# A change to a kernel

A Trainium2 kernel in raw Bass. Each change is traced through the code before it is run; then its result is given, and at the end why.

## The inputs

From the reference program:

~~~python
kernel_name = 'mk_flamingo_gated_d2_seqx_r4_3c956f'
~~~

The reference program's inputs, by name, type and shape:

~~~text
x: float32 [4, 512, 512]
ctx_1024: float32 [4, 512, 256]
g_xattn: float32 [2]
g_ffn: float32 [2]
L0_xattn_in_proj_w: float32 [512, 256]
L0_xattn_conv_w: float32 [512, 4]
L0_xattn_conv_b: float32 [512]
L0_xattn_x_proj_w: float32 [48, 512]
L0_xattn_dt_proj_w: float32 [512, 16]
L0_xattn_dt_proj_b: float32 [512]
L0_xattn_A_log: float32 [512, 16]
L0_xattn_D: float32 [512]
L0_ffn_gate_w: float32 [2048, 512]
L0_ffn_gate_b: float32 [2048]
L0_ffn_val_w: float32 [2048, 512]
L0_ffn_val_b: float32 [2048]
L0_ffn_out_w: float32 [512, 2048]
L0_ffn_out_b: float32 [512]
L1_xattn_Wq: float32 [512, 2048]
L1_xattn_Wk: float32 [256, 2048]
L1_xattn_Wv: float32 [256, 2048]
L1_xattn_Wo: float32 [2048, 512]
L1_xattn_gq: float32 [128]
L1_xattn_gk: float32 [128]
L1_ffn_gate_up_proj: float32 [4, 512, 1024]
L1_ffn_down_proj: float32 [4, 512, 512]
~~~

## The kernel

This version passes the check below. Parts that the changes do not touch are left out, as marked.

~~~python
import concourse.bass as bass
from concourse import mybir
from contextlib import ExitStack
F32 = mybir.dt.float32
BF16 = mybir.dt.bfloat16
FP8 = mybir.dt.float8e4
ALU = mybir.AluOpType
ACT = mybir.ActivationFunctionType
AXX = mybir.AxisListType.X
NB, L, DX, DC = 4, 512, 512, 256
NS = 16
HID = 2048
NH, HD = 16, 128
GH = 4
NJ = NB * NH
NE, IE = 4, 512
MAGIC = 12582912.0
EPS = 1e-5
NKS = 3
NWO = 4
NW = 3
UW = 27744
SEMS = """
p_set c_act c_dve q_abs q_sum q_mm q_thr q_rnd q_put q_raw q_part q_row
m_ip m_xp m_dt m_s m_yt m_xs m_u m_xd m_re m_ex m_ln m_da m_z m_ac m_w m_dl m_h0 m_c m_hn m_g m_x m_rv m_rs
f_t f_g f_v f_ht f_o f_x f_th f_hc f_rv f_rs f_hn f_q f_sc f_ob f_pad f_p f_h f_hq f_y
x_rv x_rs x_hn x_t x_c
k_k k_v k_n k_kc k_sq k_vc k_nv k_p k_t k_tc
a_s a_q a_nq a_pt a_o a_w a_mx a_m a_nqv a_rc a_x a_qc a_qs a_e a_ptc a_oc a_rq a_pd
e_xt e_g e_u e_d e_xc e_s e_rv e_rs e_hn e_it e_y
dve_own act_own
d_w0 d_w1 d_w2 d_ipw d_dtw d_const d_small d_c0 d_cr d_x0 d_x1 d_cb d_raw d_rows d_brow d_bcw d_bc0 d_bc1
d_st0 d_st1 d_st2 d_st3 d_kw d_vw d_ks0 d_ks1 d_ks2 d_rk
d_kt0 d_kt1 d_v0 d_v1 d_rb0 d_rb1 d_wq0 d_wq1 d_wo0 d_wo1 d_wo2 d_wo3
d_x3 d_gu0 d_gu1 d_gu2 d_gu3 d_dn0 d_dn1 d_dn2 d_dn3 d_ex0 d_ex1 d_out0 d_out1
""".split()
class Chain:
    def __init__(self, sem):
        self.sem, self.n = sem, 0
    def up(self):
        self.n += 1
        return self.sem, 1
    def now(self):
        return self.sem, self.n
QUANT = []
# ... lines 46 to 49 left out
MAMBA = [("conv", t) for t in range(4)] + [("silu", 0), ("xp", 0), ("dt", 0), ("exp", 0), ("one", 0)]
# ... lines 51 to 54 left out
    def entry(t):
        return [("e", t, 0), ("e", t, 1), ("o", t, 0), ("e", t, 2)]
# ... lines 57 to 68 left out
FFN = ffn_order()
XT = [("st", t) for t in range(4)] + [("hn", t) for t in range(4)] + [("xt", t) for t in range(4)]
LBANK = {}
# ... lines 72 to 76 left out
    for kind, t, k in FFN:
# ... lines 78 to 88 left out
KV = []
for q in range(4):
    for b in range(NB):
        KV += [(b, q, "k", i) for i in range(4)] + [(b, q, "v", 0)] + ([(NB - 1, q - 1, "r", 0)] if q and b == 0 else [])
        KV += [(b, q, "v", 1), (b, q, "n", 0), (b, q, "v", 2), (b, q, "nv", 0), (b, q, "v", 3)]
KV += [(NB - 1, 3, "r", 0)]
KBANK = {}
for x in KV:
    if x[2] != "nv":
        KBANK[x] = len(KBANK) % 3
ATTN = [x for j in range(2) for x in [("q", j, k) for k in range(4)] + [("nq", j, 0)][:1 - j]]
for j in range(NJ + 1):
    for t in range(4):
        ATTN += [("s", j, t)] if j < NJ else []
        ATTN += [("nq", j + 1, 0)] if j + 1 < NJ and t == 0 else [("q", j + 2, t - 1)] if j + 2 < NJ and t else []
    if j > 1 and j % GH == 1:
        ATTN += [("w", j // GH - 1, t) for t in range(4)]
    if j:
        ATTN += [("t", j - 1, t) for t in range(4)]
    if j < NJ:
        ATTN += [("ex", j, t) for t in range(4)] + [("rc", j, k) for k in range(5)]
    if j + 2 < NJ:
        ATTN += [("q", j + 2, 3)]
    if j:
        ATTN += [("mix", j - 1, 0)]
ATTN += [("w", NJ // GH - 1, t) for t in range(4)]
ABANK = {}
for x in ATTN:
    if x[0] in ("s", "t", "mix", "w"):
        ABANK[x] = len(ABANK) % 3
for x in ATTN:
    if x[0] in ("q", "nq"):
        ABANK[x] = 3
def expert_cols(ex):
    return [(cs, m) for cs in ((slice(0, 384), slice(384, 512)) if ex == 0 else (slice(0, 512),)) for m in range(4)]
EXP = [("ln", 0, 0)] + [("turn", 0, b) for b in range(3)]
for ex in range(NE):
    EXP += [("gu", ex, i) for i in range(len(expert_cols(ex)))] + [("next", ex, 0)] + [("dn", ex, b) for b in range(NB)]
ENGINES = ("PE", "DVE", "ACT", "POOL", "SP", "DMA", "SUM")
def mamba(b):
    out = []
    def part(name, does, *needs):
        bank = [LBANK[x] for x in [(b, *name)] if x in LBANK]
        out.append(("M", does, [(b, *n) if isinstance(n[0], str) else n for n in needs], (b, *name), bank, bank))
    for kind, i in MAMBA:
        if kind == "conv":
            part((kind, i), [("PE", 1.75), ("ACT", 0.6), ("DVE", 2.9)], *([(b - 1, "yt", 3)] if b else []))
        elif kind in ("silu", "xp", "dt", "exp", "one"):
# ... lines 137 to 158 left out
def forward(b):
    out = []
    def part(name, does, *needs, take=(), free=()):
        out.append(("F", does, [(b, *n) if isinstance(n[0], str) else n for n in needs], (b, *name), [LBANK[(b, *x)] for x in take], [LBANK[(b, *x)] for x in free]))
    for kind, t, k in FFN:
# ... lines 164 to 188 left out
    for kind, t in XT:
# ... lines 190 to 196 left out
def weights():
    out = []
    for kind, w, c in QUANT:
        if kind == "abs":
            out.append(("Q", [("DMA", 5.0), ("ACT", 2.0)], [(0, "put", w - 1, c)] if w else [], (0, kind, w, c), [], []))
        elif kind == "put":
            out.append(("Q", ([] if c else [("DVE", 0.2), ("PE", 0.2)]) + [("DVE", 2.6 if c else 3.3), ("ACT", 2.0)], [(0, "abs", w, 3)], (0, kind, w, c), [], []))
        else:
            out.append(("Q", [("ACT", 1.1), ("DVE", 2.4)] if c < 2 else [("DVE", 1.2)], [(0, "bias", 0, c - 1) if c else (0, "put", 1, 0)], (0, kind, w, c), [], []))
    return out
def keys():
    out, at = [], {x: n for n, x in enumerate(KV)}
    for n, x in enumerate(KV):
        b, q, kind, i = x
        bank = KBANK.get(x)
        does = {"k": [("PE", 1.75), ("ACT", 1.2)], "v": [("PE", 1.75), ("ACT", 0.6)], "n": [("PE", 3.7)], "nv": [("ACT", 0.25), ("POOL", 3.0)],
                "r": [("PE", 0.2), ("ACT", 0.3)] + ([("DMA", 8.0)] if q == 3 else [])}[kind]
        needs = {"nv": [("K", at.get((b, q, "n", 0)))], "n": [("K", at.get((b, q, "k", 3)))], "r": [("K", at.get((b, q, "nv", 0)))]}.get(kind, [])
        take = [] if kind == "nv" else [bank]
        out.append(("K", does, needs, ("K", n), take, [KBANK[b, q, "n", 0]] if kind == "nv" else [] if kind == "n" else take))
    return out
def context():
    out = []
    for kind, j, k in ATTN:
        does = {"q": [("PE", 0.86)] + ([("ACT", 1.3)] if k == 3 else []), "nq": [("PE", 0.92), ("ACT", 0.3), ("POOL", 1.1)], "s": [("PE", 0.86), ("DVE", 0.9)], "ex": [("ACT", 0.95)],
                "rc": [("POOL", 1.03 if k else 1.2)], "t": [("PE", 0.56), ("ACT", 0.6)], "mix": [("PE", 3.45), ("ACT", 0.6)], "w": [("PE", 3.45), ("DVE", 0.8)]}[kind]
        needs = {"q": [(j // NH, "xxt", 3)] + ([] if j else [("K", KV.index((NB - 1, 3, "n", 0)))]), "nq": [(NB, "q", j, 3)], "s": [(NB, "nq", j, 0)] + ([] if j else [("K", len(KV) - 1)]) + ([(NB, "t", j - 2, 3)] if j > 1 else []), "ex": [(NB, "s", j, 3)], "rc": [(NB, "rc", j, k - 1) if k else (NB, "ex", j, 3)],
                 "t": [(NB, "rc", j, k + 1)] + ([(NB, "mix", j - 1, 0)] if j else []), "mix": [(NB, "t", j, 3)], "w": [(NB, "mix", GH * j + GH - 1, 0)]}[kind]
        bank = [ABANK[x] for x in [(kind, j, k)] if x in ABANK]
        out.append(("A", does, needs, (NB, kind, j, k), bank if kind != "q" or k == 0 else [], bank if kind != "q" or k == 3 else []))
    return out
def experts():
    out = []
    for kind, ex, p in EXP:
        does = {"ln": [("DMA", 12.0), ("DVE", 3.0), ("POOL", 2.0), ("DVE", 1.8)], "turn": [("PE", 0.5), ("ACT", 0.6)], "gu": [("PE", 6.9), ("ACT", 0.6), ("DVE", 0.7)], "next": [("PE", 1.8), ("ACT", 2.4)], "dn": [("PE", 3.45), ("DVE", 0.8)]}[kind]
        if kind == "gu" and ex == 0:
            does = [("PE", 5.2 if p < 4 else 1.8), ("ACT", 0.5), ("DVE", 0.6)]
        needs = [(NB - 1, "xxt", 3), (NB, "w", 11, 3)] if kind == "ln" else [("E", 0)] if kind == "turn" else [("E", 3)] if kind == "gu" else [("E", len(out) - 1)]
        if (ex, p) != (0, 0) and kind != "turn" and not (ex == 0 and kind == "gu" and p < 4):
            needs.append((NB, "w", NJ // GH - 1, 3))
        out.append(("E", does, needs, ("E", len(out)), [], []))
    return out
FIRST = {"PE": "MFAQKE", "DVE": "AFMQKE", "ACT": "AFMQKE", "POOL": "MAFQKE", "DMA": "QMAFKE", "SUM": "MAFQKE"}
# ... lines 240 to 248 left out
    def tell(s, e, i):
        order[e] += [s] * (i + 1 - told[s, e])
        told[s, e] = max(told[s, e], i + 1)
# ... lines 252 to 295 left out
def flamingo(nc, A, out):
    ctx = ExitStack()
    with ctx:
        def sb(name, shape, dt=F32):
            return ctx.enter_context(nc.sbuf_tensor("s_" + name, shape, dt))
        S = {n: ctx.enter_context(nc.semaphore(n)) for n in SEMS}
        bcd = nc.dram_tensor("bc_scratch", [NB, 2 * NS, L], F32, kind="Internal").ap()
        x3d = nc.dram_tensor("x3_scratch", [NB * L, DX], F32, kind="Internal").ap()
        brd = nc.dram_tensor("bias_scratch", [128, 1024], BF16, kind="Internal").ap()
        kTd = nc.dram_tensor("k_scratch", [NJ, 128, L], F32, kind="Internal").ap()
        Vd = nc.dram_tensor("v_scratch", [NJ, 128, L], F32, kind="Internal").ap()
        rkd = nc.dram_tensor("rk_scratch", [NJ, L], F32, kind="Internal").ap()
# ... lines 308 to 332 left out
        M = sb("M", [128, 5120])
# ... lines 334 to 337 left out
        U = sb("U", [128, UW])
        banks = [ctx.enter_context(nc.psum_tensor(f"p_{i}", [128, 512], F32)) for i in range(8)]
        def rep(ap, n):
            return ap.unsqueeze(1).to_broadcast([ap.shape[0], n, ap.shape[1]])
        def flat(t):
            return t[:, :, :].rearrange("p t l -> p (t l)")
        def two(ap):
            return ap.rearrange("p (t l) -> p t l", t=2)
# ... lines 346 to 358 left out
        def term(b, i):
            n = 2 * NS * b + i
            return n % NW, 16 * (n // NW + 1)
# ... lines 362 to 368 left out
        tt = [U[:, 4096 + 512 * i:4608 + 512 * i] for i in range(2)]
        xn = U[:, 5120:5632]
        xT = [U[:, 5632 + 320 * i:5952 + 320 * i].bitcast(BF16).rearrange("p (k t) -> p k t", k=5) for i in range(2)]
        xb = U[:, 6272:6592].bitcast(BF16)
        brow = U[:, 6592:7104].bitcast(BF16)
        ltmp = [U[:, 512 * i:512 * i + 512] for i in range(4)]
        axT = [U[:, o:o + 2048].rearrange("p (k t) -> p k t", k=4) for o in (23552, 7168)]
        Pm = [U[:, 9216 + 2048 * i:11264 + 2048 * i].rearrange("p (t n) -> p t n", t=4) for i in range(2)]
        PT = U[:, 13312:15360].rearrange("p (t n) -> p t n", t=4)
        OT = [U[:, 15360 + 512 * i:15872 + 512 * i] for i in range(NWO)]
        wo = [U[:, 17408 + 512 * i:17920 + 512 * i] for i in range(NWO)]
        kT = [U[:, 19456 + 512 * i:19968 + 512 * i] for i in range(2)]
        V = [U[:, 20480 + 512 * i:20992 + 512 * i].rearrange("p (t n) -> p t n", t=4) for i in range(2)]
        rkb = [U[:, 21504 + 512 * i:22016 + 512 * i] for i in range(2)]
        wqq = [U[:, 22528 + 512 * i:23040 + 512 * i].rearrange("p (k n) -> p k n", k=4) for i in range(2)]
        qT = [U[:, 25600 + 512 * i:26112 + 512 * i] for i in range(3)]
        sq = U[:, 27136:27648]
        aq = U[:, 27648:27744]
        wd = {n: A[n].rearrange("(k p) n -> p k n", p=128) for n in ("Wq", "Wk", "Wv", "Wo")}
        def head_stats(j):
            return [aq[:, 32 + 20 * (j % 3) + 4 * i:36 + 20 * (j % 3) + 4 * i] for i in range(5)]
# ... lines 390 to 398 left out
        def ebank(i):
            return 6 + i % 2 if i < 12 else i % 8
        def tensor(e):
            freed = {}
            def vacant(bk):
                if bk in freed:
                    e.wait_ge(*freed[bk])
            def pe_quant():
                for kind, w, c in QUANT:
                    if kind == "put" and c == 0:
                        e.wait_ge(S["p_set"], 8)
                        e.wait_ge(S["q_sum"], w + 1)
                        vacant(6)
                        e.matmul(banks[6][:, 0:1], onesf, wab[:, 12 + w:13 + w], start=True, stop=True).then_inc(S["q_mm"], 1)
                        freed[6] = (S["q_thr"], w + 1)
                    yield
# ... lines 415 to 458 left out
            def bias(t, bk, group, o):
                r = slice(32 * group, 32 * group + 9)
                e.matmul(banks[bk][:], xT[t % 2][r, 4, :], brow[r, o:o + 512], start=True, stop=False)
            def product(t, bk, ch, wt):
                for k in range(4):
                    ins = e.matmul(banks[bk][:], xT[t % 2][:, k, :], wt[:, k, ch * 512:(ch + 1) * 512], start=False, stop=(k == 3))
                return ins
# ... lines 466 to 511 left out
            def pe_turn(b):
                for kind, t in XT:
                    if kind == "xt":
                        bk = LBANK[b, "xt", t]
                        vacant(bk)
                        e.wait_ge(S["x_hn"], 4 * b + t + 1)
                        for k in range(4):
                            ins = e.transpose(banks[bk][:, k * 128:(k + 1) * 128], ltmp[t][:, k * 128:(k + 1) * 128], identf[:])
                        ins.then_inc(S["x_t"], 1)
                        freed[bk] = (S["x_c"], 4 * b + t + 1)
                    yield
# ... lines 523 to 559 left out
            def pe_attn():
                for kind, j, k in ATTN:
# ... lines 562 to 565 left out
                    if kind == "q":
# ... lines 567 to 571 left out
                        if k == 3:
                            ins.then_inc(S["a_q"], 1)
                    elif kind == "nq":
                        e.wait_ge(S["a_qs"], j + 1)
                        for t in range(4):
                            ins = e.matmul(banks[bk][:, t:t + 1], sq[:, t * 128:(t + 1) * 128], ones[:], start=True, stop=True)
                        ins.then_inc(S["a_nq"], 1)
                        freed[bk] = (S["a_nqv"], j + 1)
                    elif kind == "s":
                        if k == 0:
                            e.wait_ge(S["a_qc"], j + 1)
                            e.wait_ge(S[f"d_kt{j % 2}"], 16 * (j // 2 + 1))
                        e.matmul(banks[bk][:], qT[j % 3][:, k * 128:(k + 1) * 128], kT[j % 2], start=True, stop=True).then_inc(S["a_s"], 1)
                        freed[bk] = (S["a_mx"], 4 * j + k + 1)
                    elif kind == "t":
                        e.wait_ge(S["a_pd"], 4 * j + k + 1)
                        for kt in range(4):
                            ins = e.transpose(banks[bk][:, kt * 128:(kt + 1) * 128], Pm[j % 2][:, k, kt * 128:(kt + 1) * 128], identf[:])
                        ins.then_inc(S["a_pt"], 1)
                        freed[bk] = (S["a_ptc"], 4 * j + k + 1)
                    elif kind == "mix":
                        e.wait_ge(S[f"d_v{j % 2}"], 16 * (j // 2 + 1))
                        e.wait_ge(S["a_ptc"], 4 * j + 4)
                        for kt in range(4):
                            ins = e.matmul(banks[bk][:], V[j % 2][:, kt, :], PT[:, kt, :], start=(kt == 0), stop=(kt == 3))
                        ins.then_inc(S["a_o"], 1)
                        freed[bk] = (S["a_oc"], j + 1)
                    elif kind == "w":
                        if k == 0:
                            e.wait_ge(S["a_oc"], GH * j + GH)
                            for h in range(GH * j, GH * j + GH):
                                e.wait_ge(S[f"d_wo{h % NWO}"], 16 * (h // NWO + 1))
                        for i in range(GH):
                            h = (GH * j + i) % NWO
                            ins = e.matmul(banks[bk][:], OT[h][:, k * 128:(k + 1) * 128], wo[h], start=(i == 0), stop=(i == GH - 1))
                        ins.then_inc(S["a_w"], 1)
                        freed[bk] = (S["a_x"], 4 * j + k + 1)
                    yield
            def pe_experts():
                i = 0
                def turn(ex, bs):
                    nonlocal i
                    for b in bs:
                        bk = ebank(i)
                        i += 1
                        vacant(bk)
                        e.wait_ge(S["e_hn"], 4 * ex + b + 1)
                        for k in range(4):
                            ins = e.transpose(banks[bk][:, k * 128:(k + 1) * 128], etmp[b][:, k * 128:(k + 1) * 128], identf[:])
                        ins.then_inc(S["e_xt"], 1)
                        freed[bk] = (S["e_xc"], 4 * ex + b + 1)
# ... lines 623 to 662 left out
        def vector(e):
            v = Chain(S["dve_own"])
            def rowstat(src, dst, tmp, rv):
                e.bn_stats(tmp, src).then_inc(*v.up())
                e.wait_ge(*v.now())
                e.bn_aggr(dst, tmp).then_inc(*v.up())
                e.wait_ge(*v.now())
                e.tensor_scalar(dst[:, 1:2], dst[:, 1:2], EPS, None, ALU.add).then_inc(S[rv], 1)
            def constants():
                e.wait_ge(S["c_act"], 2)
                e.tensor_scalar(Aneg, Aneg, -1.0, None, ALU.mult).then_inc(S["c_dve"], 1)
                e.tensor_scalar(obt[:], obt[:], gts[:, 2:3], None, ALU.mult).then_inc(S["c_dve"], 1)
                e.tensor_tensor(gqk[:, 0:1], gqk[:, 0:1], gqk[:, 1:2], ALU.mult).then_inc(S["c_dve"], 1)
                e.wait_ge(S["c_dve"], 3)
                e.tensor_scalar(gqk[:, 0:1], gqk[:, 0:1], HD ** -0.5, None, ALU.mult).then_inc(S["c_dve"], 1)
            def dve_quant():
                for kind, w, c in QUANT:
                    if kind == "put":
                        if c == 0:
# ... lines 682 to 684 left out
                            e.tensor_scalar(gam[:, w:w + 1], banks[6][:, 0:1], 1.0 / (DX * HID), EPS, ALU.mult, ALU.max).then_inc(*v.up())
                            e.wait_ge(*v.now())
                            e.reciprocal(thr[:, w:w + 1], gam[:, w:w + 1]).then_inc(S["q_thr"], 1)
                            e.wait_ge(S["q_thr"], w + 1)
# ... lines 689 to 790 left out
            def quant_row(src, amax, dst, sc, mul, last):
                e.tensor_scalar(sc[:, 0:1], amax, mul, EPS, ALU.mult, ALU.max).then_inc(*v.up())
                e.wait_ge(*v.now())
                e.reciprocal(sc[:, 1:2], sc[:, 0:1]).then_inc(*v.up())
                e.wait_ge(*v.now())
                e.tensor_scalar(sc[:, 1:2], sc[:, 1:2], 127.0 * mul, None, ALU.mult).then_inc(*v.up())
                e.wait_ge(*v.now())
                e.tensor_scalar(src, src, sc[:, 1:2], MAGIC, ALU.mult, ALU.add).then_inc(*v.up())
                e.wait_ge(*v.now())
                e.tensor_scalar(dst, src, MAGIC, 127.0, ALU.subtract, ALU.min).then_inc(*(last or v.up()))
            def dve_ffn(b):
                x = xr[b % 2]
                for kind, t, k in FFN:
# ... lines 804 to 808 left out
                    elif kind == "e" and k == 1:
# ... lines 810 to 814 left out
                        e.tensor_reduce(qt[:, 8:9], xn, AXX, ALU.max, apply_absolute_value=True).then_inc(*v.up())
                        e.wait_ge(*v.now())
                        if f:
                            e.wait_ge(S["f_t"], f)
# ... lines 819 to 823 left out
                        for i in range(3):
                            e.wait_ge(*v.now())
                            ins = e.tensor_copy(z[:, :, 3 * i:3 * i + 3], p.unsqueeze(2).to_broadcast([128, 4, 3]))
                            ins.then_inc(*(v.up() if i < 2 else (S["f_q"], 1)))
                            if i < 2:
                                e.wait_ge(*v.now())
                                e.tensor_tensor(qt[:, 22 + i:23 + i], p, z[:, 0, 3 * i:3 * i + 1], ALU.subtract).then_inc(*v.up())
                                p = qt[:, 22 + i:23 + i]
                        e.tensor_scalar(qt[:, 12:13], qt[:, 10:11], gam[:, 0:1], 0.5 / 127.0, ALU.mult, ALU.mult).then_inc(*v.up())
                        e.tensor_scalar(qt[:, 13:14], qt[:, 10:11], gam[:, 1:2], 2.0 / 127.0, ALU.mult, ALU.mult).then_inc(*v.up())
                        e.wait_ge(*v.now())
                        e.tensor_tensor(qt[:, 13:14], qt[:, 13:14], qt[:, 12:13], ALU.mult).then_inc(S["f_sc"], 1)
                    elif kind == "m" and k % 2 == 1:
# ... lines 837 to 848 left out
                    elif kind == "l" and k == 0:
                        e.wait_ge(S["f_h"], 4 * f + 4)
                        e.tensor_reduce(qt[:, 16:17], h, AXX, ALU.max, apply_absolute_value=True).then_inc(*v.up())
                        e.wait_ge(*v.now())
                        if f:
                            e.wait_ge(S["f_ht"], 4 * f)
                        quant_row(h, qt[:, 16:17], hq, qt[:, 18:20], 0.5, (S["f_hq"], 1))
                        e.tensor_scalar(qt[:, 20:21], qt[:, 18:19], gam[:, 2:3], 1.0 / 127.0, ALU.mult, ALU.mult).then_inc(*v.up())
                        e.wait_ge(*v.now())
                        e.tensor_scalar(qt[:, 20:21], qt[:, 20:21], gts[:, 2:3], None, ALU.mult).then_inc(*v.up())
                    elif kind == "l" and k == 4:
                        e.wait_ge(S["f_o"], f + 1)
                        e.wait_ge(S["f_ob"], f + 1)
                        e.wait_ge(*v.now())
                        e.scalar_tensor_tensor(xt, banks[LBANK[b, "o", t]][:], qt[:, 20:21], xt, ALU.mult, ALU.add).then_inc(S["f_y"], 1)
                    yield
            def dve_turn(b):
                x = xr[b % 2]
                for kind, t in XT:
                    if kind == "st":
                        if t == 0:
                            e.wait_ge(S["f_y"], 4 * b + 4)
                        rowstat(x[:, t, :], aq[:, 8 * t:8 * t + 2], aq[:, 8 * t + 2:8 * t + 8], "x_rv")
                    elif kind == "hn":
                        e.wait_ge(S["x_rs"], 4 * b + t + 1)
                        e.tensor_scalar(ltmp[t], x[:, t, :], aq[:, 8 * t:8 * t + 1], aq[:, 8 * t + 1:8 * t + 2], ALU.subtract, ALU.mult).then_inc(S["x_hn"], 1)
                    yield
            def dve_keys():
                for _ in KV:
                    yield
            def dve_attn():
                for kind, j, k in ATTN:
                    mx, nm, sm, rc, rq = head_stats(j)
                    if kind == "s":
                        if k == 0:
                            e.wait_ge(S["a_rq"], j + 1)
                            e.wait_ge(S[f"d_rb{j % 2}"], 16 * (j // 2 + 1))
                            if j >= 2:
                                e.wait_ge(S["a_pt"], 4 * (j - 2) + 4)
                        e.wait_ge(S["a_s"], 4 * j + k + 1)
                        e.tensor_tensor_reduce(out=Pm[j % 2][:, k, :], in0=banks[ABANK[kind, j, k]][:], in1=rkb[j % 2], scale=rq[:, k:k + 1], scalar=-3.0e38,
                                               op0=ALU.mult, op1=ALU.max, accum_out=mx[:, k:k + 1]).then_inc(S["a_mx"], 1)
                        if k == 3:
                            e.wait_ge(S["a_mx"], 4 * j + 4)
                            e.tensor_scalar(nm, mx, -1.0, None, ALU.mult).then_inc(S["a_m"], 1)
                    elif kind == "w":
                        x = xr[j // 4 % 2]
                        e.wait_ge(S["a_w"], 4 * j + k + 1)
                        e.scalar_tensor_tensor(x[:, k, :], banks[ABANK[kind, j, k]][:], gts[:, 1:2], x[:, k, :], ALU.mult, ALU.add).then_inc(S["a_x"], 1)
                    yield
            def dve_experts():
                i = 0
                def rows(ex, bs):
                    x = xr[ex % 2]
                    for b in bs:
# ... lines 904 to 950 left out
        def scalar(e):
            v = Chain(S["act_own"])
            def constants():
                e.wait_ge(S["d_const"], 64)
                e.activation(gts[:], gts[:], ACT.Tanh).then_inc(S["c_act"], 1)
                e.activation(Aneg, Aneg, ACT.Exp).then_inc(S["c_act"], 1)
            def act_quant():
                for kind, w, c in QUANT:
# ... lines 959 to 969 left out
                    elif kind == "bias" and c < 2:
                        e.wait_ge(S["q_raw"], 2 + c)
                        e.copy(part, raw).then_inc(S["q_part"], 1)
                    yield
            def act_mamba(b):
                def decay(i):
                    n, g = divmod(i, 2)
                    av = two(dA[i % 2])
                    if i >= 2:
                        e.wait_ge(S["m_s"], 32 * b + i - 1)
                    for t in range(2):
                        e.activation(av[:, t, 1:512], dl[:, 2 * g + t, 1:512], ACT.Exp, scale=Aneg[:, 2 * g + t, n:n + 1]).then_inc(S["m_da"], 1)
# ... lines 982 to 1019 left out
            def act_ffn(b):
                for kind, t, k in FFN:
                    f, qt = 4 * b + t, fq[:, 32 * t:32 * t + 32]
                    if kind == "e" and k == 2:
                        if f >= 2:
                            e.wait_ge(S["f_v"], 4 * (f - 1))
                        e.wait_ge(S["f_t"], f + 1)
                        e.copy(xT[t % 2].rearrange("p k t -> p (k t)"), banks[LBANK[b, "e", t]][:, 0:320].bitcast(BF16)).then_inc(S["f_x"], 1)
                    elif kind == "m" and k % 2 == 0:
                        i = 4 * f + k // 2
# ... lines 1030 to 1035 left out
                    elif kind == "l" and k in (1, 2):
                        for k4 in (2 * k - 2, 2 * k - 1):
                            if k4 == 0 and f:
                                e.wait_ge(S["f_o"], f)
                            e.wait_ge(S["f_ht"], 4 * f + k4 + 1)
                            e.copy(hT[:, 4 * k4:4 * k4 + 4, :].rearrange("p k t -> p (k t)"), banks[LBANK[b, "ht", t, k4]][:, 0:256].bitcast(BF16)).then_inc(S["f_hc"], 1)
                    yield
            def act_turn(b):
                for kind, t in XT:
                    if kind == "xt":
                        if t == 0 and b >= 2:
                            e.wait_ge(S["a_q"], NH * (b - 1))
                        e.wait_ge(S["x_t"], 4 * b + t + 1)
                        e.copy(axT[b % 2][:, :, t * 128:(t + 1) * 128], banks[LBANK[b, "xt", t]][:].rearrange("p (k t) -> p k t", k=4)).then_inc(S["x_c"], 1)
                    yield
            def act_keys():
                for b, q, kind, i in KV:
# ... lines 1053 to 1056 left out
                    if kind == "k":
                        e.wait_ge(S["k_k"], 4 * n + i + 1)
                        e.copy(ks[s % NKS][:, i, :], banks[bk][:]).then_inc(S["k_kc"], 1)
                        if i == 0 and n:
                            e.wait_ge(S["k_n"], n)
                        e.activation(ksq[i], banks[bk][:], ACT.Square).then_inc(S["k_sq"], 1)
                    elif kind == "v":
                        e.wait_ge(S["k_v"], 4 * n + i + 1)
                        e.copy(ks[s % NKS][:, :, i * 128:(i + 1) * 128], banks[bk][:].rearrange("p (h d) -> p h d", h=4)).then_inc(S["k_vc"], 1)
                    elif kind == "nv":
                        e.wait_ge(S["k_n"], n + 1)
# ... lines 1068 to 1070 left out
                    elif kind == "r":
                        e.wait_ge(S["k_t"], q + 1)
                        if q:
                            e.wait_ge(S["d_rk"], 16 * NB * q)
                        e.copy(rkt, banks[bk][0:64, 0:128]).then_inc(S["k_tc"], 1)
                    yield
            def act_attn():
                for kind, j, k in ATTN:
                    mx, nm, sm, rc, rq = head_stats(j)
                    if kind == "q" and k == 3:
                        e.wait_ge(S["a_q"], j + 1)
                        if j == 0:
                            e.wait_ge(S["c_dve"], 4)
                        bk = ABANK["q", j, 0]
                        if j >= 3:
                            e.wait_ge(S["a_s"], 4 * (j - 3) + 4)
                        e.activation(qT[j % 3], banks[bk][:], ACT.Copy, scale=gqk[:, 0:1]).then_inc(S["a_qc"], 1)
                        if j:
                            e.wait_ge(S["a_nq"], j)
                        e.activation(sq, banks[bk][:], ACT.Square).then_inc(S["a_qs"], 1)
                    elif kind == "nq":
                        e.wait_ge(S["a_nq"], j + 1)
                        if j >= 3:
                            e.wait_ge(S["a_mx"], 4 * (j - 3) + 4)
                        e.activation(rq, banks[ABANK[kind, j, k]][:, 0:4], ACT.Copy, bias=EPS, scale=1.0 / HD).then_inc(S["a_nqv"], 1)
                    elif kind == "ex":
                        if k == 0:
                            e.wait_ge(S["a_m"], j + 1)
                            if j >= 3:
                                e.wait_ge(S["a_rc"], j - 2)
                        e.activation(Pm[j % 2][:, k, :], Pm[j % 2][:, k, :], ACT.Exp, bias=nm[:, k:k + 1], scale=1.0, accum_out=sm[:, k:k + 1]).then_inc(S["a_e"], 1)
                    elif kind == "t":
                        e.wait_ge(S["a_pt"], 4 * j + k + 1)
                        if k == 0 and j:
                            e.wait_ge(S["a_o"], j)
                        e.copy(PT[:, :, k * 128:(k + 1) * 128], banks[ABANK[kind, j, k]][:].rearrange("p (k t) -> p k t", k=4)).then_inc(S["a_ptc"], 1)
                    elif kind == "mix":
                        e.wait_ge(S["a_o"], j + 1)
                        if j >= NWO:
                            e.wait_ge(S["a_w"], 4 * ((j - NWO) // GH + 1))
                        e.copy(OT[j % NWO], banks[ABANK[kind, j, k]][:]).then_inc(S["a_oc"], 1)
                    yield
            def act_experts():
                i = 0
                def turn(ex, bs):
                    nonlocal i
                    for b in bs:
                        bk = ebank(i)
                        i += 1
                        e.wait_ge(S["e_xt"], 4 * ex + b + 1)
                        if ex >= 2 and b == 0:
                            e.wait_ge(S["e_u"], 8 + 4 * (ex - 2))
                        e.copy(exT[ex % 2][:, :, b * 128:(b + 1) * 128], banks[bk][:].rearrange("p (k t) -> p k t", k=4)).then_inc(S["e_xc"], 1)
                ns = 0
                for kind, ex, p in EXP:
                    if kind == "turn":
                        turn(0, [p])
                    elif kind == "gu":
                        cs, m = expert_cols(ex)[p]
                        if cs.start and m == 0:
                            turn(0, [3])
                        bk = ebank(i)
                        i += 2
                        e.wait_ge(S["e_g"], ns + 1)
                        if ns >= 2:
                            e.wait_ge(S["e_it"], ns - 1)
                        e.activation(etr[ns % 2][:, cs], banks[bk][:, cs], ACT.Silu).then_inc(S["e_s"], 1)
                        ns += 1
                    elif kind == "next":
                        if ex + 1 < NE:
                            turn(ex + 1, range(NB))
                    elif kind == "dn":
                        i += 1
                    yield
# ... lines 1145 to 1148 left out
        def gpsimd(e):
            def setup():
                e.memset(ones[:], 1.0).then_inc(S["p_set"], 1)
                e.memset(onesf, 1.0).then_inc(S["p_set"], 1)
                e.memset(mhalf[:], -0.5).then_inc(S["p_set"], 1)
                e.memset(mone[:], -1.0).then_inc(S["p_set"], 1)
                e.memset(identf[:], 0.0).then_inc(S["p_set"], 1)
                e.wait_ge(S["p_set"], 5)
                e.affine_select(out=identf[:], in_=identf[:], compare_op=ALU.not_equal, fill=1.0, base=0,
                                pattern=[[-1, 128]], channel_multiplier=1).then_inc(S["p_set"], 1)
                e.wait_ge(S["p_set"], 6)
                e.tensor_copy(identb[:], identf[:]).then_inc(S["p_set"], 1)
                e.memset(raw, 0.0).then_inc(S["p_set"], 1)
            def power(ap, wait, done):
                e.wait_ge(*wait)
                e.tensor_tensor(ap, ap, mhalf[:, 0:ap.shape[1]], ALU.pow).then_inc(S[done], 1)
            def pool_quant():
                for _ in QUANT:
                    yield
            def pool_mamba(b):
                for kind, i in MAMBA:
                    if kind == "ln":
                        power(st[:, 8 * i + 1:8 * i + 2], (S["m_rv"], 4 * b + i + 1), "m_rs")
                    elif kind == "out":
                        g, (s, _) = i % 2, term(b, i)
                        e.wait_ge(S["m_c"], 32 * b + i + 1)
                        if i >= 2:
                            last, count = term(b, i - 2)
                            e.wait_ge(S[f"d_w{last}"], count)
                        e.dma_start(u[:, 2 * g:2 * g + 2, :], two(wy[s]), accum_op=ALU.add).then_inc(S[f"d_w{s}"], 16)
                    yield
# ... lines 1180 to 1194 left out
            def pool_turn(b):
                for kind, t in XT:
                    if kind == "st":
                        power(aq[:, 8 * t + 1:8 * t + 2], (S["x_rv"], 4 * b + t + 1), "x_rs")
                    yield
            def pool_keys():
                for b, q, kind, i in KV:
                    if kind == "nv":
                        power(krs[:, 16 * b:16 * b + 16], (S["k_nv"], NB * q + b + 1), "k_p")
                    yield
            def pool_attn():
                for kind, j, k in ATTN:
# ... lines 1207 to 1213 left out
                        e.tensor_tensor(rc, sm, mone[:, 0:4], ALU.pow).then_inc(S["a_rc"], 1)
                    elif kind == "rc":
                        e.wait_ge(S["a_rc"], j + 1)
                        P = Pm[j % 2][:, k - 1, :]
                        e.tensor_scalar(P, P, rc[:, k - 1:k], 1.0, ALU.mult, ALU.mult).then_inc(S["a_pd"], 1)
                    yield
            def pool_experts():
                def rows(ex, bs):
                    for b in bs:
                        power(st[:, 8 * b + 1:8 * b + 2], (S["e_rv"], 4 * ex + b + 1), "e_rs")
# ... lines 1224 to 1239 left out
        def sync(e):
            def load_x(b):
                e.dma_start(xr[b % 2][:], A["x"][b].rearrange("(t p) d -> p t d", p=128)).then_inc(S[f"d_x{b % 2}"], 16)
            def ctx_view(b):
                return A["ctxT"][b].rearrange("(t p) l -> p t l", p=128)
            def load_ipw():
                e.dma_start(ipw, A["ipwT"].rearrange("(t p) e -> p t e", p=128)).then_inc(S["d_ipw"], 16)
                e.dma_start(dtw, A["dtwT"]).then_inc(S["d_dtw"], 16)
            def load_stage(w, c):
                src = A[("gateT", "valT", "outT")[w]].rearrange("(t p) h -> p t h", p=128)
                if w:
                    e.wait_ge(S["q_put"], 4 * (w - 1) + c + 1)
                if w < 2:
                    e.dma_start(stg[c], src[:, c, :]).then_inc(S[f"d_st{c}"], 16)
                else:
                    e.dma_start(stg[c].rearrange("p (t h) -> p t h", t=4), src[:, 4 * c:4 * c + 4, :]).then_inc(S[f"d_st{c}"], 16)
            def load_kw(q):
                if q:
                    e.wait_ge(S["k_k"], 4 * NB * q)
                e.dma_start(wk, wd["Wk"][:, :, q * 512:q * 512 + 512]).then_inc(S["d_kw"], 16)
            def load_vw(q):
                if q:
                    e.wait_ge(S["k_v"], 4 * NB * q)
                e.dma_start(wv, wd["Wv"][:, :, q * 512:q * 512 + 512]).then_inc(S["d_vw"], 16)
# ... lines 1264 to 1284 left out
            def sp_quant():
                for kind, w, c in QUANT:
                    if kind == "abs" and (w or c >= 2):
                        load_stage(w, c)
                    if (kind, w, c) == QUANT[-1]:
                        e.wait_ge(S["q_row"], 1)
                        e.dma_start(brd, rows_).then_inc(S["d_rows"], 16)
                    yield
            def sp_mamba(b):
                def spread(n):
                    kk = NS * b + n
                    if kk >= 2:
                        e.wait_ge(S["m_c"], 2 * kk - 2)
                    if n == 0 and b:
                        e.wait_ge(S["m_ip"], 4 * b + 4)
                    for i in range(2):
                        e.dma_start(bcs[n % 2][:, i, :], bcd[b, i * NS + n].partition_broadcast(128)).then_inc(S[f"d_bc{n % 2}"], 16)
# ... lines 1302 to 1318 left out
            def sp_ffn(b):
                for kind, t, k in FFN:
                    if kind == "e" and t == 0 and k == 0 and b == 0:
                        e.wait_ge(S["q_put"], 12)
                        e.wait_ge(S["d_rows"], 16)
                        e.dma_start(brow, brd).then_inc(S["d_brow"], 16)
                    yield
            def sp_turn(b):
                for _ in XT:
                    yield
# ... lines 1329 to 1364 left out
            def load_wq(j):
                e.dma_start(wqq[j % 2], wd["Wq"][:, :, j % NH * 128:j % NH * 128 + 128]).then_inc(S[f"d_wq{j % 2}"], 16)
            def load_wo(j):
                e.dma_start(wo[j % NWO], wd["Wo"][:, j % NH, :]).then_inc(S[f"d_wo{j % NWO}"], 16)
            def load_k(j):
                e.dma_start(kT[j % 2], kTd[j]).then_inc(S[f"d_kt{j % 2}"], 16)
            def load_rk(j):
                e.dma_start(rkb[j % 2], rkd[j].partition_broadcast(128)).then_inc(S[f"d_rb{j % 2}"], 16)
            def load_v(j):
                e.dma_start(V[j % 2], Vd[j].rearrange("p (k d) -> p k d", k=4)).then_inc(S[f"d_v{j % 2}"], 16)
            def fetch_w(ex):
                e.dma_start(egu[ex], A["gate_up"][ex].rearrange("(k p) n -> p k n", p=128)).then_inc(S[f"d_gu{ex}"], 16)
                e.dma_start(edn[ex], A["down"][ex].rearrange("(k p) n -> p k n", p=128)).then_inc(S[f"d_dn{ex}"], 16)
            def sp_attn():
                for kind, j, k in ATTN:
                    if kind == "nq" and j + 2 < NJ:
                        e.wait_ge(S["a_q"], j + 1)
                        load_wq(j + 2)
                    elif kind == "ex" and k == 3 and j + 2 < NJ:
                        e.wait_ge(S["a_s"], 4 * j + 4)
                        load_k(j + 2)
                        e.wait_ge(S["a_mx"], 4 * j + 4)
                        load_rk(j + 2)
                    elif kind == "s" and k == 0 and j >= 2 and j < NJ:
                        e.wait_ge(S["a_o"], j - 1)
                        load_v(j)
                    elif kind == "w" and k == 3:
                        e.wait_ge(S["a_w"], 4 * j + 4)
                        for h in range(GH * j + NWO, min(GH * j + NWO + GH, NJ)):
                            load_wo(h)
                        if j % 4 == 3:
                            b = j // 4
                            for t in range(4):
                                e.wait_ge(S["a_x"], 4 * j + t + 1)
                                e.dma_start(x3d[b * L + t * 128:b * L + (t + 1) * 128, :], xr[b % 2][:, t, :]).then_inc(S["d_x3"], 16)
                            if b + 2 < NB:
# ... lines 1401 to 1407 left out
            def fetch_x(ex, bs):
                for b in bs:
                    e.dma_start(xr[ex % 2][:, b, :], x3v[ex, b]).then_inc(S[f"d_ex{ex % 2}"], 16)
            def sp_experts():
                for kind, ex, p in EXP:
# ... lines 1413 to 1415 left out
                    elif kind == "gu" and ex == 0 and p == 4:
                        e.wait_ge(S["d_x3"], 64 * 4)
                        fetch_x(0, [3])
                        fetch_x(1, range(NB))
                        e.wait_ge(S["a_w"], 4 * NJ // GH)
                        for n in range(1, NE):
                            fetch_w(n)
# ... lines 1423 to 1439 left out
        def _(e):
            tensor(e)
        @block.vector
        def _(e):
            vector(e)
        @block.scalar
        def _(e):
            scalar(e)
        @block.gpsimd
        def _(e):
            gpsimd(e)
        @block.sync
        def _(e):
            sync(e)
def kernel(**inputs):
# ... lines 1455 to 1477 left out
    for name, a in host.items():
        a = np.ascontiguousarray(a)
        arrays[f"in_{name}"] = a
        aps[name] = nc.dram_tensor(f"in_{name}", a.shape, mybir.dt.from_np(a.dtype), kind="ExternalInput").ap()
    o = nc.dram_tensor("out_x", (NB, L, DX), F32, kind="ExternalOutput").ap()
# ... lines 1483 to 1486 left out
~~~

## The check

Each version is built for the chip and then run in the instruction-level simulator with its race detector on. The run must end, and the outputs must be finite and agree with the reference within bounds. A version can fail by a data race, a semaphore race, a deadlock, NaN or inf, wrong values, a read of memory that it has not written, or a refusal by the build. The simulator fills memory that was never written with NaN and refuses most reads of bytes that still belong to an earlier tile.

## Change 1, to the kernel above

~~~diff
--- before.py
+++ after.py
@@ -26,12 +26,12 @@
 f_t f_g f_v f_ht f_o f_x f_th f_hc f_rv f_rs f_hn f_q f_sc f_ob f_pad f_p f_h f_hq f_y
 x_rv x_rs x_hn x_t x_c
 k_k k_v k_n k_kc k_sq k_vc k_nv k_p k_t k_tc
-a_s a_q a_nq a_pt a_o a_w a_mx a_m a_nqv a_rc a_x a_qc a_qs a_e a_ptc a_oc a_rq a_pd
+a_s a_q a_nq a_pt a_o a_w a_mx a_m a_nqv a_rc a_x a_qc a_qs a_e a_ptc a_oc a_rq a_pd a_tr
 e_xt e_g e_u e_d e_xc e_s e_rv e_rs e_hn e_it e_y
 dve_own act_own
 d_w0 d_w1 d_w2 d_ipw d_dtw d_const d_small d_c0 d_cr d_x0 d_x1 d_cb d_raw d_rows d_brow d_bcw d_bc0 d_bc1
 d_st0 d_st1 d_st2 d_st3 d_kw d_vw d_ks0 d_ks1 d_ks2 d_rk
-d_kt0 d_kt1 d_v0 d_v1 d_rb0 d_rb1 d_wq0 d_wq1 d_wo0 d_wo1 d_wo2 d_wo3
+d_kt0 d_kt1 d_v0 d_v1 d_pt0 d_pt1 d_rb0 d_rb1 d_wq0 d_wq1 d_wo0 d_wo1 d_wo2 d_wo3
 d_x3 d_gu0 d_gu1 d_gu2 d_gu3 d_dn0 d_dn1 d_dn2 d_dn3 d_ex0 d_ex1 d_out0 d_out1
 """.split()
 class Chain:
@@ -96,21 +96,28 @@
 for x in KV:
     if x[2] != "nv":
         KBANK[x] = len(KBANK) % 3
+J0 = NJ - NH
 ATTN = [x for j in range(2) for x in [("q", j, k) for k in range(4)] + [("nq", j, 0)][:1 - j]]
-for j in range(NJ + 1):
+for j in range(NJ + 2):
     for t in range(4):
         ATTN += [("s", j, t)] if j < NJ else []
+        ATTN += [("tr", j - 1, t)] if J0 < j <= NJ else []
         ATTN += [("nq", j + 1, 0)] if j + 1 < NJ and t == 0 else [("q", j + 2, t - 1)] if j + 2 < NJ and t else []
-    if j > 1 and j % GH == 1:
-        ATTN += [("w", j // GH - 1, t) for t in range(4)]
-    if j:
+    if J0 < j <= NJ:
+        ATTN += [("mv", j - 1, 0)]
+    g = j // GH - 1
+    if g >= 0 and j % GH == (1 if g < J0 // GH else 2):
+        ATTN += [("w", g, t) for t in range(4)]
+    if 0 < j <= J0:
         ATTN += [("t", j - 1, t) for t in range(4)]
     if j < NJ:
         ATTN += [("ex", j, t) for t in range(4)] + [("rc", j, k) for k in range(5)]
     if j + 2 < NJ:
         ATTN += [("q", j + 2, 3)]
-    if j:
+    if 0 < j <= J0:
         ATTN += [("mix", j - 1, 0)]
+    elif j > J0 + 1:
+        ATTN += [("mix", j - 2, 0)]
 ATTN += [("w", NJ // GH - 1, t) for t in range(4)]
 ABANK = {}
 for x in ATTN:
@@ -219,9 +226,10 @@
     out = []
     for kind, j, k in ATTN:
         does = {"q": [("PE", 0.86)] + ([("ACT", 1.3)] if k == 3 else []), "nq": [("PE", 0.92), ("ACT", 0.3), ("POOL", 1.1)], "s": [("PE", 0.86), ("DVE", 0.9)], "ex": [("ACT", 0.95)],
-                "rc": [("POOL", 1.03 if k else 1.2)], "t": [("PE", 0.56), ("ACT", 0.6)], "mix": [("PE", 3.45), ("ACT", 0.6)], "w": [("PE", 3.45), ("DVE", 0.8)]}[kind]
-        needs = {"q": [(j // NH, "xxt", 3)] + ([] if j else [("K", KV.index((NB - 1, 3, "n", 0)))]), "nq": [(NB, "q", j, 3)], "s": [(NB, "nq", j, 0)] + ([] if j else [("K", len(KV) - 1)]) + ([(NB, "t", j - 2, 3)] if j > 1 else []), "ex": [(NB, "s", j, 3)], "rc": [(NB, "rc", j, k - 1) if k else (NB, "ex", j, 3)],
-                 "t": [(NB, "rc", j, k + 1)] + ([(NB, "mix", j - 1, 0)] if j else []), "mix": [(NB, "t", j, 3)], "w": [(NB, "mix", GH * j + GH - 1, 0)]}[kind]
+                "rc": [("POOL", 1.03 if k else 1.2)], "tr": [("DVE", 0.65)], "mv": [("DMA", 6.0)], "t": [("PE", 0.56), ("ACT", 0.6)], "mix": [("PE", 3.45), ("ACT", 0.6)], "w": [("PE", 3.45), ("DVE", 0.8)]}[kind]
+        needs = {"q": [(j // NH, "xxt", 3)] + ([] if j else [("K", KV.index((NB - 1, 3, "n", 0)))]), "nq": [(NB, "q", j, 3)], "s": [(NB, "nq", j, 0)] + ([] if j else [("K", len(KV) - 1)]) + ([(NB, "t" if j - 2 < J0 else "tr", j - 2, 3)] if j > 1 else []), "ex": [(NB, "s", j, 3)], "rc": [(NB, "rc", j, k - 1) if k else (NB, "ex", j, 3)],
+                 "t": [(NB, "rc", j, k + 1)] + ([(NB, "mix", j - 1, 0)] if j else []), "mix": [(NB, "t", j, 3) if j < J0 else (NB, "mv", j, 0)], "tr": [(NB, "rc", j, k + 1)] + ([(NB, "mv", j - 1, 0)] if j > J0 else []),
+                 "mv": [(NB, "tr", j, 3), (NB, "mix", j - 1 if j == J0 else j - 2, 0)], "w": [(NB, "mix", GH * j + GH - 1, 0)]}[kind]
         bank = [ABANK[x] for x in [(kind, j, k)] if x in ABANK]
         out.append(("A", does, needs, (NB, kind, j, k), bank if kind != "q" or k == 0 else [], bank if kind != "q" or k == 3 else []))
     return out
@@ -375,6 +383,8 @@
         axT = [U[:, o:o + 2048].rearrange("p (k t) -> p k t", k=4) for o in (23552, 7168)]
         Pm = [U[:, 9216 + 2048 * i:11264 + 2048 * i].rearrange("p (t n) -> p t n", t=4) for i in range(2)]
         PT = U[:, 13312:15360].rearrange("p (t n) -> p t n", t=4)
+        turned = U[:, 2048:4096]
+        blocks = [U[:, o:o + 2048] for o in (13312, 0)]
         OT = [U[:, 15360 + 512 * i:15872 + 512 * i] for i in range(NWO)]
         wo = [U[:, 17408 + 512 * i:17920 + 512 * i] for i in range(NWO)]
         kT = [U[:, 19456 + 512 * i:19968 + 512 * i] for i in range(2)]
@@ -591,9 +601,14 @@
                         freed[bk] = (S["a_ptc"], 4 * j + k + 1)
                     elif kind == "mix":
                         e.wait_ge(S[f"d_v{j % 2}"], 16 * (j // 2 + 1))
-                        e.wait_ge(S["a_ptc"], 4 * j + 4)
+                        if j < J0:
+                            e.wait_ge(S["a_ptc"], 4 * j + 4)
+                            now = PT
+                        else:
+                            e.wait_ge(S[f"d_pt{j % 2}"], 64 * ((j - J0) // 2 + 1))
+                            now = blocks[j % 2].rearrange("p (a k q) -> p k a q", a=4, k=4)
                         for kt in range(4):
-                            ins = e.matmul(banks[bk][:], V[j % 2][:, kt, :], PT[:, kt, :], start=(kt == 0), stop=(kt == 3))
+                            ins = e.matmul(banks[bk][:], V[j % 2][:, kt, :], now[:, kt], start=(kt == 0), stop=(kt == 3))
                         ins.then_inc(S["a_o"], 1)
                         freed[bk] = (S["a_oc"], j + 1)
                     elif kind == "w":
@@ -883,7 +898,9 @@
                         if k == 0:
                             e.wait_ge(S["a_rq"], j + 1)
                             e.wait_ge(S[f"d_rb{j % 2}"], 16 * (j // 2 + 1))
-                            if j >= 2:
+                            if j >= J0 + 2:
+                                e.wait_ge(S["a_tr"], 4 * (j - 2 - J0) + 4)
+                            elif j >= 2:
                                 e.wait_ge(S["a_pt"], 4 * (j - 2) + 4)
                         e.wait_ge(S["a_s"], 4 * j + k + 1)
                         e.tensor_tensor_reduce(out=Pm[j % 2][:, k, :], in0=banks[ABANK[kind, j, k]][:], in1=rkb[j % 2], scale=rq[:, k:k + 1], scalar=-3.0e38,
@@ -891,6 +908,12 @@
                         if k == 3:
                             e.wait_ge(S["a_mx"], 4 * j + 4)
                             e.tensor_scalar(nm, mx, -1.0, None, ALU.mult).then_inc(S["a_m"], 1)
+                    elif kind == "tr":
+                        e.wait_ge(S["a_pd"], 4 * j + k + 1)
+                        if k == 0 and j > J0:
+                            e.wait_ge(S[f"d_pt{(j - 1) % 2}"], 64 * ((j - 1 - J0) // 2 + 1))
+                        e.transpose(turned.rearrange("p (c k t s) -> p t k c s", c=4, k=4, t=4)[:, k],
+                                    Pm[j % 2][:, k, :].rearrange("p (k c r) -> p k c r", k=4, c=4)).then_inc(S["a_tr"], 1)
                     elif kind == "w":
                         x = xr[j // 4 % 2]
                         e.wait_ge(S["a_w"], 4 * j + k + 1)
@@ -1108,7 +1131,10 @@
                         e.wait_ge(S["a_o"], j + 1)
                         if j >= NWO:
                             e.wait_ge(S["a_w"], 4 * ((j - NWO) // GH + 1))
-                        e.copy(OT[j % NWO], banks[ABANK[kind, j, k]][:]).then_inc(S["a_oc"], 1)
+                        o, i = OT[j % NWO], banks[ABANK[kind, j, k]][:]
+                        if j >= J0:
+                            o, i = o.rearrange("p (t a s) -> p t a s", t=4, a=4), i.rearrange("p (a t s) -> p t a s", t=4, a=4)
+                        e.copy(o, i).then_inc(S["a_oc"], 1)
                     yield
             def act_experts():
                 i = 0
@@ -1385,9 +1411,18 @@
                         load_k(j + 2)
                         e.wait_ge(S["a_mx"], 4 * j + 4)
                         load_rk(j + 2)
-                    elif kind == "s" and k == 0 and j >= 2 and j < NJ:
+                    elif kind == "s" and k == 0 and 2 <= j < J0 + 2:
                         e.wait_ge(S["a_o"], j - 1)
                         load_v(j)
+                    elif kind == "mix" and J0 <= j < NJ - 2:
+                        e.wait_ge(S["a_o"], j + 1)
+                        load_v(j + 2)
+                    elif kind == "mv":
+                        e.wait_ge(S["a_tr"], 4 * (j - J0) + 4)
+                        e.wait_ge(S["a_o"], j if j == J0 else j - 1)
+                        for c in range(4):
+                            e.dma_start(blocks[j % 2][32 * c:32 * c + 32, :].rearrange("r (a f) -> r a f", a=4),
+                                        turned.rearrange("(a r) (c f) -> c r a f", a=4, c=4)[c]).then_inc(S[f"d_pt{j % 2}"], 16)
                     elif kind == "w" and k == 3:
                         e.wait_ge(S["a_w"], 4 * j + 4)
                         for h in range(GH * j + NWO, min(GH * j + NWO + GH, NJ)):
~~~

### Trace

1. The hunks in order.
   - SEMS: adds `a_tr`, `d_pt0`, `d_pt1`.
   - ATTN: `J0 = 48`, loop to `NJ + 2`. Heads 48 to 63 get `tr` and `mv` in place of `t`, their `mix` comes two trips after `s`, and late `w` groups move.
   - `context`: costs and needs for the new parts.
   - Buffers: `turned` = U[2048:4096]; `blocks` at U[13312:15360] (old `PT`) and U[0:2048] (old `ltmp`).
   - PE `mix`: late heads read `blocks` after `d_pt`.
   - DVE: `s` waits `a_tr` for Pm reuse; new 32-block transposes.
   - ACT `mix`: permuted copy into `OT`.
   - SP: late `load_v` moves to `mix`; new `mv` issues four DMAs.

2. Semaphore total. The rows hold 12, 24, 20, 5, 10, 18, 11, 2, 18, 10, 12 and 13 names, so 155 before and 158 after, below the Trainium skill's 256 per core, of which some are reserved. Likely closed.

3. Schedule.
   - j=48 emits s48, t47, mix47, with no tr. j=49 emits s49,t followed by tr48,t, then mv48, and no mix. j=50 emits tr49, mv49, mix48. j=64 emits tr63, mv63, mix62. j=65 emits mix63 only. Each head is mixed once.
   - For `w`: g=11 at j=49, after mix47 at 48. g=12 at j=54, after mix51 at 53. g=14 at j=62. g=15 after the loop. At j=50, g=11 wants remainder 1, so nothing repeats.
   - OT reuse: copy 52 waits `a_w` 52, and w12 precedes mix52 in trip 54. No cycle here.

4. Do the values land on the right keys and queries?
   - The input block (kk,c) of tile t holds queries 32a+s on partitions and keys kk*128+32c+r on columns. The output is `"p t k c s"` at t, free offset 512c+128kk+32t+s. A 32x32 block transpose puts key r on partition 32a+r.
   - DMA c names partition 32c+r, block a, as its destination, so the key within chunk kk sits on partition 32c+r, matching `V[:, kt, :]`.
   - `now[:, kt]` is [128,4,128], 512 columns ordered (a,t,s). The ACT copy turns (a t s) into (t a s), which is query 128t+32a+s. `OT` keeps its former meaning.

5. Is Pm overwritten early?
   - s50 waits `a_tr` 4*(0)+4=4, which is all of head 48. s63 waits 4*13+4=56, through head 61. s48 and s49 wait `a_pt` 188 and 192, and t still runs through head 47, so 192 is reached.
   - tr48,k waits `a_pd` 192+k+1. Pool raises `a_pd` after its in-place scaling. Closed by those counts.

6. `turned` and `blocks`.
   - mv48 waits `a_tr` 4 and `a_o` 48, so mix47 has read PT before blocks[0] is written. mv49 waits `a_tr` 8 and `a_o` 48. mv50 waits `a_o` 49, mix48 done, before overwriting blocks[0]. mv63 waits `a_o` 62, meaning mix61 done.
   - tr49 waits `d_pt0` 64, tr50 `d_pt1` 64, tr51 `d_pt0` 128. Each needs the four DMAs, so `turned` is no longer being read.
   - mix48 waits `d_pt0` 64 and mix63 waits `d_pt1` 512, and eight odd heads give 8*64=512.
   - Can a later batch meet an earlier wait on one semaphore? mv50 issues only after mix48, which itself waited the full 64. tr49's wait precedes tr50, which mv50 requires. Ordered.

7. `load_v`. Trips s2 to s49 load 2 to 49; mix48 to mix61 load 50 to 63. load 50 waits `a_o` 49, so V[0] is free; d_v0 then reaches 16*26, which mix50 expects. SP has mv49 before mix48, and mv49 needs only mix47, so this added SP wait does not close a loop on itself.

8. Who else uses U[0:4096]? `ltmp` is read by the turn of batch 3; head 48's q needs `(3,"xxt",3)` in the plan, and tr48 depends on q48 through scores and `a_pd`. Expert 0 can start after w11 while these heads run. Its buffers `etmp`, `egu`, `edn`, `exT` lie in left-out lines, so an overlap is neither shown nor excluded.

9. Operand legality.
   - The DVE transpose goes SBUF to SBUF on 128 partitions and 512 columns, both multiples of 32; the Trainium skill's VectorE page gives it 32x32 blocks into SBUF. Patterns have three free dims, unit inner step.
   - The matmul's moving operand has 512 columns per partition and one PSUM bank of output. ACT reads PSUM and writes SBUF, which is allowed.
   - `head_stats(j)` and `xr` indices are unaffected. Whether PE's left-out bank lookup skips `tr` is not visible, but `ex` and `rc` already lack banks.

10. The DMA source. `turned.rearrange("(a r) (c f) -> c r a f", a=4, c=4)[c]` has dims r (one partition), a (32 partitions), f. The a dim is a non-leading one stepping whole partitions. The Trainium skill's DMA page warns that such an SBUF-side pattern builds and runs, but the chip takes partitions from dim 0 only and mis-addresses. On silicon the blocks for a=1 to 3 would be wrong.
    - Does this decide the check? The check builds and then simulates. Read as its flat indexing names the bytes, the pattern stays inside U[2048:4096], all written by tr before the read, and gives step 4's values. Whether the simulator follows the chip's dim-0 rule is not printed. If it does, wrong values or an out-of-range read would follow. This remains an open risk.

11. Weighing. Counts, reuse, permutation and order close in steps 3 to 7. The riskiest new access is the `mv` read of `turned`: its ordering closes with `e.wait_ge(S["a_tr"], 4 * (j - J0) + 4)`, while its partition stepping is safe only under flat addressing. After that comes a possible overlap with unseen expert buffers. The printed lines show no race or deadlock, and the pattern names the intended bytes, so the forecast is a narrow pass in the simulator, with a plain reservation about the chip.

Verdict before the run: it passes the check (chance of passing: 54 in 100).

### Result

The version was refused by the build.

~~~text
AssertionError: Cannot rearrange SBTensorHandle or PSumTensorHandle across different partitions
  line 1486, in flamingo: @block.sync
  line 1488, in _: sync(e)
  line 1469, in sync: next(streams[s], None)
  line 1425, in sp_attn: turned.rearrange("(a r) (c f) -> c r a f", a=4, c=4)[c]).then_inc(S[f"d_pt{j % 2}"], 16)
~~~

## Trying a fix

Step 10 named it: in `mv`, `"(a r) (c f) -> c r a f"` puts partition block `a` behind `r`, the cross-partition rearrange refused at line 1425. The repair needs one DMA per `(a, c)`, so sixteen increments of 16 make 256 per head, and both `d_pt` waits must follow.

~~~diff
--- before.py
+++ after.py
@@ -606,5 +606,5 @@
                             now = PT
                         else:
-                            e.wait_ge(S[f"d_pt{j % 2}"], 64 * ((j - J0) // 2 + 1))
+                            e.wait_ge(S[f"d_pt{j % 2}"], 256 * ((j - J0) // 2 + 1))
                             now = blocks[j % 2].rearrange("p (a k q) -> p k a q", a=4, k=4)
                         for kt in range(4):
@@ -912,5 +912,5 @@
                         e.wait_ge(S["a_pd"], 4 * j + k + 1)
                         if k == 0 and j > J0:
-                            e.wait_ge(S[f"d_pt{(j - 1) % 2}"], 64 * ((j - 1 - J0) // 2 + 1))
+                            e.wait_ge(S[f"d_pt{(j - 1) % 2}"], 256 * ((j - 1 - J0) // 2 + 1))
                         e.transpose(turned.rearrange("p (c k t s) -> p t k c s", c=4, k=4, t=4)[:, k],
                                     Pm[j % 2][:, k, :].rearrange("p (k c r) -> p k c r", k=4, c=4)).then_inc(S["a_tr"], 1)
@@ -1422,6 +1422,7 @@
                         e.wait_ge(S["a_o"], j if j == J0 else j - 1)
                         for c in range(4):
-                            e.dma_start(blocks[j % 2][32 * c:32 * c + 32, :].rearrange("r (a f) -> r a f", a=4),
-                                        turned.rearrange("(a r) (c f) -> c r a f", a=4, c=4)[c]).then_inc(S[f"d_pt{j % 2}"], 16)
+                            for a in range(4):
+                                e.dma_start(blocks[j % 2][32 * c:32 * c + 32, 512 * a:512 * a + 512],
+                                            turned[32 * a:32 * a + 32, 512 * c:512 * c + 512]).then_inc(S[f"d_pt{j % 2}"], 16)
                     elif kind == "w" and k == 3:
                         e.wait_ge(S["a_w"], 4 * j + 4)
~~~

Each DMA now takes 32 partitions through dim 0 on both sides, and its 512 columns keep the (k, t, s) order that `mix` reads. Both waits ask for all sixteen increments, and each `d_pt` semaphore ends at 2048. A ceiling on that count is a small risk. The larger one was hidden by the refusal: expert 0 may use U[0:4096] in left-out lines while late heads run. A pass is somewhat likelier than a failure. Chance of passing: 66 in 100.

The patched version passed the check.

The pass confirms that slices with whole partitions in dim 0 are accepted, and that the counts of 256 suit sixteen transfers. The patch cures the fault. It gives up four larger transfers per head for sixteen, while the plan's `"mv": [("DMA", 6.0)]` stays as it was. The three hunks ran together, so none is proven alone, and the patched version was not run on a chip.

## Why change 1 failed

The rule that decides the case is the builder's own assertion: a view in SBUF or PSUM may not be rearranged across different partitions, and this pattern cuts the partition axis into `a` and `r` and puts `a` behind `r`. Before the change, the late heads turned their blocks through PE and `PT`, with no DMA between partitions.

On a chip. The build refuses this version, so no program exists and nothing reaches a chip.

The trace in hindsight. Step 10 quoted the operand and the dim-0 rule, then let it go. It asked only whether the simulator follows the chip, and relied on the skill's DMA page, where such a pattern builds and runs. That does not vouch for this builder's `rearrange`. The pattern visibly divides the partition axis, while the other SBUF rearranges printed keep it whole and first, as in `"p (t n) -> p t n"`; splits like `"(t p) d -> p t d"` stand on DRAM tensors. Step 11 then ranked an open fault below a pass. Step 2 miscounts: the second and third rows of `SEMS` hold 23 and 19 names, so the totals are 153 and 156, still below the 256 on the core, of which some are reserved. The counts of 64 and 512 in step 6 fit the four-transfer form; they become 256 and 2048 in the patched version. For the expert-buffer overlap left open in step 8, the patched version's run reported no race, though the lines that would show why are left out.

To carry over. When a change to a raw Bass kernel rearranges an SBUF or PSUM view, check that the pattern leaves the partition axis undivided and first; if it splits that axis, expect this builder to refuse it. For a DMA from SBUF to SBUF, slice whole ranges of partitions on both sides instead, and recount the semaphore waits if the number of transfers changes.
